# A change to a kernel

A Trainium2 kernel in raw Bass. Each change is traced through the code before it is run; then its result is given, and at the end why.

## The inputs

From the reference program:

~~~python
kernel_name = 'mk_adj_resnorm_d1_adj_r2_d5b27e'
_drawn_inputs = setup_inputs
def setup_inputs(seed: int=0):
    np.random.seed(seed)
    _w = jnp.asarray
    def _rec_inputs():
        import jax
        import jax.numpy as jnp
        _gk = jax.random.key(seed)
        x = -0.0001538 + 1 * jax.random.normal(jax.random.fold_in(_gk, 1), (128, 128, 384), jnp.float32)
        _a = jax.random.bernoulli(jax.random.fold_in(_gk, 2), 0.03125, (128, 128, 128))
        _a = jnp.logical_or(_a, jnp.eye(128, dtype=bool))
        adj = _a
        return (x, adj)
    x, adj = _rec_inputs()
    def _L0_gnn_setup():
        import jax, jax.numpy as jnp
        import numpy as np
        B, S, H = (4, 1024, 384)
        NUM_HEADS = 6
        HEAD_SIZE = H // NUM_HEADS
        NEG = -9000000000000000.0
        def _heads(x):
            b, s, _ = x.shape
            return x.reshape(b, s, NUM_HEADS, HEAD_SIZE).transpose(0, 2, 1, 3)
        key = jax.random.key(seed)
        ks = jax.random.split(key, 10)
        seq_inputs = jax.random.normal(ks[0], (B, S, H), dtype=jnp.float32)
        gm = jax.random.randint(ks[1], (B, S, S), 0, 2) > 0
        graph_mask = gm | jnp.eye(S, dtype=bool)[None]
        sc = 1.0 / np.sqrt(H)
        Wq = jax.random.normal(ks[2], (H, H), dtype=jnp.float32) * sc
        bq = jnp.zeros((H,), dtype=jnp.float32)
        Wk = jax.random.normal(ks[3], (H, H), dtype=jnp.float32) * sc
        bk = jnp.zeros((H,), dtype=jnp.float32)
        Wv = jax.random.normal(ks[4], (H, H), dtype=jnp.float32) * sc
        bv = jnp.zeros((H,), dtype=jnp.float32)
        Wf = jax.random.normal(ks[5], (H, H), dtype=jnp.float32) * sc
        bf = jnp.zeros((H,), dtype=jnp.float32)
        return {'seq_inputs': seq_inputs, 'Wq': Wq, 'bq': bq, 'Wk': Wk, 'bk': bk, 'Wv': Wv, 'bv': bv, 'Wf': Wf, 'bf': bf, 'graph_mask': graph_mask}
    _L0_gnn_all = _L0_gnn_setup()
    _L0_gnn_in = {k: v for k, v in _L0_gnn_all.items() if k in ('Wq', 'bq', 'Wk', 'bk', 'Wv', 'bv', 'Wf', 'bf')}
    del _L0_gnn_all
    return {'x': x, 'adj': adj, 'L0_gnn_Wq': _L0_gnn_in['Wq'], 'L0_gnn_bq': _L0_gnn_in['bq'], 'L0_gnn_Wk': _L0_gnn_in['Wk'], 'L0_gnn_bk': _L0_gnn_in['bk'], 'L0_gnn_Wv': _L0_gnn_in['Wv'], 'L0_gnn_bv': _L0_gnn_in['bv'], 'L0_gnn_Wf': _L0_gnn_in['Wf'], 'L0_gnn_bf': _L0_gnn_in['bf']}
def setup_inputs(seed=0):
    import zlib
    import numpy as np
    out = dict(_drawn_inputs(seed))
    spreads = {'L0_gnn_bq': (0.0, 0.1),
     'L0_gnn_bk': (0.0, 0.1),
     'L0_gnn_bv': (0.0, 0.1),
     'L0_gnn_bf': (0.0, 0.1)}
    factors = {}
    for name, (base, spread) in spreads.items():
        noise = np.random.default_rng([zlib.crc32(name.encode()), seed]).standard_normal(out[name].shape)
        drawn = base * np.exp(spread * noise) if base else spread * noise
        out[name] = jnp.asarray(drawn.astype(out[name].dtype))
    for name, factor in factors.items():
        out[name] = (out[name] * factor).astype(out[name].dtype)
    return out
~~~

## The kernel

This version passes the check below. Parts that the changes do not touch are left out, as marked.

~~~python
from contextlib import ExitStack
import concourse.bass as bass
from concourse import mybir
ALU = mybir.AluOpType
ACT = mybir.ActivationFunctionType
AX = mybir.AxisListType
F32 = mybir.dt.float32
F32R = mybir.dt.float32r
U8 = mybir.dt.uint8
P = 128
BATCH = 128
SEQ = 128
HID = 384
HEADS = 6
HEAD = HID // HEADS
KC = HID // P
MATS = HEADS // 2
GROUP = 4
SET = 2 * GROUP
GTOK = GROUP * SEQ
SETS = BATCH // SET
LAST = SETS - 1
BANK = 512
BLK = 32
BLOCKS = SEQ // BLK
# ... lines 26 to 31 left out
LATE = BATCH - 2 * SET
BY_SCALAR = tuple(range(LATE - GROUP, BATCH - 1))
# ... lines 34 to 38 left out
CTX_BANKS = ((2, 5, 6), (7, 0, 3))
WHOLE_BANKS = (1, 4)
# ... lines 41 to 47 stand in the diff
    value = (n + 1) * per
    if isinstance(value, int) and value <= 0:
        return
    eng.wait_ge(sem, value)
def run_steps(eng, step):
    for s in range(FIRST_LOOPED):
        step(s)
    with eng.Fori(FIRST_LOOPED, END_LOOPED) as i:
# ... lines 56 to 58 left out
def is_step(s, n):
    return isinstance(s, int) and s == n
def attention_block(nc, x, adj, wq, bq, wk, bk, wv, bv, wf, bf, out):
    ctx = ExitStack()
    with ctx:
        def sb(name, shape, dt=F32):
            return ctx.enter_context(nc.sbuf_tensor(name, shape, dt))
        def sem(name):
            return ctx.enter_context(nc.semaphore(name))
        x_in = sb("x_in", [P, SET, HID])
        x_blocks = sb("x_blocks", [P, KC, GROUP * BLOCKS, BLK])
        xT = sb("xT", [P, KC, GROUP, SEQ])
# ... lines 71 to 74 left out
        qT = sb("qT", [P, 2, MATS, GTOK])
        kT = sb("kT", [P, 2, MATS, GTOK])
        v_next = sb("v_next", [P, SET, HID])
# ... lines 78 to 84 left out
        p_turned = sb("p_turned", [P, 2, BLOCKS, HEADS, BLK])
        pT = sb("pT", [P, SET, BLOCKS, HEADS, BLK])
        p_out = nc.dram_tensor("p_out", (SET, P, HEADS * SEQ), F32).ap()
# ... lines 88 to 100 left out
        ident = sb("ident", [P, P])
# ... lines 102 to 104 left out
        bias_row = sb("bias_row", [P, HID])
        later = probs[:, GROUP:SET, :, :].rearrange("p e h k -> p (e h k)")
        bv_rows = later[:, 0:KC * HID].rearrange("p (c n) -> p c n", n=HID)
        bf_row = later[:, KC * HID:(KC + 1) * HID]
        ones = later[:, (KC + 1) * HID:(KC + 1) * HID + P]
        ones_hi, bv_hi, bv_lo = cT_lo[:, 0, 0:P], cT_hi[:, 1, 0:HID], cT_lo[:, 1, 0:HID]
        def ps(name, banks):
            return ctx.enter_context(nc.psum_tensor(name, [P, banks * BANK], F32))
        scores_ps = ps("scores_ps", 6)
        work_ps = [ps("work_ps0", 1), ps("work_ps1", 1)]
        def apart(eng):
            eng.nop(nofuse=True)
        def bank(b):
            return work_ps[b - 6][:, :] if b >= 6 else scores_ps[:, b * BANK:(b + 1) * BANK]
# ... lines 119 to 129 stand in the diff
                return bank(6 + e % 2)
            if is_step(s, LAST) and e >= GROUP:
                return bank(LAST_V_BANKS[e - GROUP])
            return bank(V_BANKS[e])
        def qk_bank(s, j):
            if is_step(s, 0):
                return bank(6 + j % 2)
            if is_step(s, 1) and j < HALVED:
                return bank(HALF_PAIRS[1][j % 2])
            return bank(WHOLE_BANKS[j % 2])
        bias_bank = bank(5)[:, 0:HID]
        def stats_slot(n, e):
            return n - LATE + SET if isinstance(n, int) and n >= LATE else e
# ... lines 143 to 152 stand in the diff
                return xT_hi[:, at, :, :], xT_lo[:, at, :, :]
            return cT_hi[:, :, :], cT_lo[:, :, :]
        def tokens(e, count=1):
            return slice(e % GROUP * SEQ, (e % GROUP + count) * SEQ)
        def chunks(ap):
            return ap[:, 0:HID].rearrange("p (c s) -> p c s", c=KC)
        def by_matmul(n):
            return isinstance(n, int) and n < GROUP
        def xT_source(e, n, count=1):
            return chunks(bank(e)) if by_matmul(n) else xT_slots(e, count)
        def xT_slots(e, count):
            first = e % GROUP
            return xT[:, :, first:first + count, :].rearrange("p k n s -> p k (n s)")
        x_loaded = [sem(f"x_loaded{n}") for n in range(SET)]
        late_x_loaded = [sem(f"late_x_loaded{n}") for n in range(3)]
        x_blocks_loaded = sem("x_blocks_loaded")
# ... lines 169 to 174 stand in the diff
        w_part_loaded = {m: [sem(f"w{m}_loaded{k}") for k in range(KC)] for m in "qkv"}
        qk_biases_loaded = sem("qk_biases_loaded")
# ... lines 177 to 181 left out
        ones_ready = sem("ones_ready")
# ... lines 183 to 187 left out
        scores_done = sem("scores_done")
        v_done = sem("v_done")
# ... lines 190 to 194 left out
        xT_split = sem("xT_split")
        x_turned = sem("x_turned")
        blocks_turned = sem("blocks_turned")
        max_found = sem("max_found")
        sum_inverted = sem("sum_inverted")
        y_added = sem("y_added")
        y_stats = sem("y_stats")
        y_aggr = sem("y_aggr")
        var_ready = sem("var_ready")
        cT_hi_ready = sem("cT_hi_ready")
# ... lines 205 to 210 stand in the diff
        masked_ready = sem("masked_ready")
        x_biased = sem("x_biased")
# ... lines 213 to 218 left out
        def halved(s):
            return not isinstance(s, int) or s >= 2
# ... lines 221 to 226 left out
        def job(j):
            mat, m = QK_JOBS[j % NJ]
            dst, col = (qT, bq_col) if mat == "q" else (kT, bk_col)
            return dst[:, j // NJ, m, :], col[:, m:m + 1]
        def ctx_count(s, half, m):
            return KC * (2 * s + half) + m + 1
        def load_weight_rows(eng, m, w, k):
            eng.dma_start(w_raw[m][:, k, :], w[k * P:(k + 1) * P, :]).then_inc(w_part_loaded[m][k], DMA)
        def load_weight_part(eng, m, w, k):
            cols = slice(k * P, (k + 1) * P)
            eng.dma_start(w_raw[m][:, :, cols], w[:, cols].rearrange("(c p) n -> p c n", p=P)
                          ).then_inc(w_part_loaded[m][k], DMA)
        def part(m, k):
            return (slice(k, k + 1), slice(0, HID)) if m == "v" else (slice(0, KC), slice(k * P, (k + 1) * P))
        def load_bias_column(eng, dst, b, loaded):
# ... lines 242 to 248 stand in the diff
                              p_out[e].rearrange("(a i) (b f) -> b i a f", a=BLOCKS, b=BLOCKS)[b]
                              ).then_inc(pT_landed[e], DMA)
        block = ctx.enter_context(nc.Block())
        @block.sync
        def _(sp):
            def load_x(s, e):
# ... lines 255 to 257 left out
                past(sp, y_stored[e], s - 1, per=DMA)
                sp.dma_start(x_in[:, e, :], x[bass.ds(n, 1), :, :].rearrange("b p d -> p (b d)")
                             ).then_inc(x_loaded[e], DMA)
# ... lines 261 to 268 stand in the diff
            def load_x_blocks(s, half, moves):
                n = s * SET + half * GROUP
# ... lines 271 to 273 left out
                for m in moves:
                    k, b = m // BLOCKS, m % BLOCKS
                    first = k * P + b * BLK
                    sp.dma_start(x_blocks[b * BLK:(b + 1) * BLK, k, :, :],
                                 rows[:, :, first:first + BLK]).then_inc(x_blocks_loaded, DMA)
            def load_adj(s, half):
                n = s * SET + half * GROUP
                past(sp, masked_ready, n - SET + GROUP - 1)
                sp.dma_start(adj_u8[:, half, :, :], adj[bass.ds(s * 2 * GROUP + half * GROUP, GROUP), :, :].rearrange("b q k -> q b k")
                             ).then_inc(adj_loaded[half], DMA)
            def wait_for_reads(s):
                for e in range(SET):
# ... lines 286 to 293 stand in the diff
                    sp.wait_ge(scalar_y_ready, BY_SCALAR.index(n) + 1)
                elif isinstance(n, int) and n == BATCH - 1:
# ... lines 296 to 298 left out
                sp.dma_start(out[bass.ds(n, 1), :, :].rearrange("b p d -> p (b d)"), x_slot(n, e)
                             ).then_inc(y_stored[e], DMA)
            def step(s):
                more = not isinstance(s, int) or s + 2 <= LAST
                if more:
                    load_x_blocks(s + 2, 0, range(KC * BLOCKS))
# ... lines 305 to 324 left out
                load_blocks(sp, s, 4)
                if more:
                    load_x_blocks(s + 2, 1, range(6, 12))
                store_blocks(s, 6)
                load_blocks(sp, s, 5)
                store_blocks(s, 7)
                for e in (6, 7):
                    load_blocks(sp, s, e)
# ... lines 333 to 336 left out
                    return
                for e in range(GROUP):
# ... lines 339 to 345 stand in the diff
                load_x(0, 0)
                load_weight_rows(sp, "v", wv, 1)
# ... lines 348 to 355 left out
                sp.dma_start(bf_row, bf.rearrange("(a n) -> a n", a=1).broadcast_to([P, HID])
                             ).then_inc(vf_biases_loaded, DMA)
                sp.dma_start(w_raw["f"][:, :, :], wf.rearrange("(c p) n -> p c n", p=P)).then_inc(wf_loaded, DMA)
                load_x_blocks(0, 1, range(KC * BLOCKS))
                load_adj(0, 0)
                load_adj(0, 1)
                load_x_blocks(1, 0, range(KC * BLOCKS))
                store_blocks(0, 0)
                load_x_blocks(1, 1, range(KC * BLOCKS))
                load_adj(1, 0)
                load_adj(1, 1)
                for e in range(1, GROUP):
                    store_blocks(0, e)
                    load_blocks(sp, 0, e - 1)
# ... lines 370 to 390 stand in the diff
                    store_y(s - 1, e)
# ... lines 392 to 396 left out
            for e in range(SET):
                sp.wait_ge(y_stored[e], DMA * SETS)
        @block.tensor
        def _(pe):
            def split_product(dst, pairs, done, n_chunks=KC):
                for k in range(n_chunks):
                    s_hi, s_lo, m_hi, m_lo = pairs(k)
                    nc.tensor.matmul(dst, s_hi, m_hi, start=k == 0, stop=False)
                    nc.tensor.matmul(dst, s_hi, m_lo, start=False, stop=False)
                    last = nc.tensor.matmul(dst, s_lo, m_hi, start=False, stop=k == n_chunks - 1)
                last.then_inc(done, 1)
            def wait_for_score_pair(s, half, pair):
                n = s * SET
                if half == 0:
                    if is_step(s, 0):
                        if pair == 0:
# ... lines 413 to 418 stand in the diff
                            pe.wait_ge(cT_split, ctx_count(s - 2, 1, KC - 1))
                        elif pair == 1:
                            past(pe, y_added, n - 2 * SET + 3)
                            past(pe, v_copied, n + 3)
                    elif pair == 0:
                        past(pe, y_added, n - SET - 2)
                    elif pair == 1:
                        past(pe, y_added, n - SET - 1)
                        past(pe, v_copied, n + 4)
                    else:
                        past(pe, v_copied, n + 6)
                elif is_step(s, 0):
                    past(pe, v_copied, (4, 6, 7)[pair])
                elif pair < 2:
# ... lines 433 to 437 left out
            def scores(s, half):
# ... lines 439 to 441 left out
                for e in range(half * GROUP, (half + 1) * GROUP):
                    for h in range(HEADS):
# ... lines 444 to 447 left out
                        last = nc.tensor.matmul(score_tile(e, h), qT[rows, half, h // 2, tokens(e)],
                                                kT[rows, half, h // 2, tokens(e)], start=True, stop=True)
# ... lines 450 to 456 stand in the diff
                                            v[:, e, h * HEAD:(h + 1) * HEAD], pT[:, e, :, h, :],
                                            start=True, stop=True)
                return last
            def ctx_group(s, half):
                n = (s + 1) * SET
                group = range(half * GROUP, (half + 1) * GROUP)
# ... lines 463 to 469 stand in the diff
                            past(pe, pT_landed[e], s, per=BLOCKS * DMA)
                            for m in range(KC):
                                last = ctx_matmuls(s, e, m)
                                if e == SET - 1:
                                    last.then_inc(ctx_done, 1)
                        return
# ... lines 476 to 483 stand in the diff
                        past(pe, max_found, n + (6 if half == 0 and m < 2 else 7))
                    for e in group:
                        last = ctx_matmuls(s, e, m)
                    last.then_inc(ctx_done, 1)
            def out_product(s, e):
                half = e // GROUP
                if is_step(s, 0) and e == 0:
                    pe.wait_ge(w_split["f"], KC)
                pe.wait_ge(cT_split, ctx_count(s, half, KC - 1))
                if is_step(s, LAST - 2) and e >= 6:
                    past(pe, max_found, LAST * SET + 1)
# ... lines 495 to 503 stand in the diff
                    past(pe, v_copied, (s + 2) * SET + 3)
                hi, lo = split_ctx_at(s, half)
                split_product(out_bank(s, e)[:, 0:HID], lambda k: (
                    hi[:, k, tokens(e)], lo[:, k, tokens(e)], w_hi["f"][:, k, :], w_lo["f"][:, k, :]), out_done)
            def qk_product(s, j):
# ... lines 509 to 512 left out
                past(pe, xT_split, s * SET + half * GROUP + GROUP - 1)
                if is_step(s, 0):
                    if j < 2:
                        pe.wait_ge(v_copied, GROUP - 1 + j)
# ... lines 517 to 529 left out
            def qk_halves(s, j):
# ... lines 531 to 539 left out
                for k in range(KC):
                    for w, moving in ((w_hi, xT_hi), (w_hi, xT_lo), (w_lo, xT_hi)):
                        for half in range(2):
                            rows = slice(half * HEAD, (half + 1) * HEAD)
                            last = nc.tensor.matmul(bank(HALF_PAIRS[j][half]), w[mat][rows, k, cols],
# ... lines 545 to 551 left out
            def v_product(s, e):
                n = s * SET + e
                past(pe, xT_split, n)
# ... lines 555 to 569 stand in the diff
                    past(pe, v_copied, n - 5)
                elif is_step(s, 1):
                    if e < GROUP:
                        past(pe, max_found, SET - 1)
                    else:
                        pe.wait_ge(qk_copied, copies(1, 2 * NJ - 2))
                else:
                    past(pe, y_added, (s - 2) * SET + (3 if e == 4 else e))
                split_product(v_bank(s, e)[:, 0:HID], v_operands(e), v_done)
            def first_v():
                pe.wait_ge(xT_hi_ready, 1)
                dst = v_bank(0, 0)[:, 0:HID]
                for k in range(KC):
# ... lines 583 to 586 left out
                    nc.tensor.matmul(dst, x_hi, v_lo, start=False, stop=False)
                    if k == 0:
                        pe.wait_ge(xT_split, 1)
                    last = nc.tensor.matmul(dst, x_lo, v_hi, start=False, stop=k == KC - 1)
                    if k == 0:
                        transpose_x(1)
                last.then_inc(v_done, 1)
            def transpose_x(e):
                pe.wait_ge(x_loaded[e], DMA)
                for k in range(KC):
                    last = nc.tensor.transpose(bank(e)[:, k * SEQ:(k + 1) * SEQ],
                                               x_in[:, e, k * P:(k + 1) * P], ident[:, :])
# ... lines 599 to 605 stand in the diff
                nc.tensor.matmul(bias_bank, ones_hi, bv_hi, start=True, stop=False)
                nc.tensor.matmul(bias_bank, ones_hi, bv_lo, start=False, stop=True).then_inc(bias_mm, 1)
            def step(s):
# ... lines 609 to 613 left out
                if halved(s + 1):
                    for j in (2, 3):
                        qk_halves(s + 1, j)
                    for half in range(2):
                        ctx_group(s - 1, half)
                for j in range(HALVED if halved(s + 1) else 0, 2 * NJ):
                    qk_product(s + 1, j)
                for half in range(1 if is_step(s, LAST - 1) else 2):
                    if not is_step(s, 0):
                        for e in range(half * GROUP, (half + 1) * GROUP):
                            out_product(s - 1, e)
                    for e in range(half * GROUP, (half + 1) * GROUP):
                        v_product(s + 1, e)
            def ending():
                scores(LAST, 0)
# ... lines 629 to 644 stand in the diff
                transpose_x(2)
                v_product(0, 1)
                transpose_x(3)
                v_product(0, 2)
                v_product(0, 3)
# ... lines 650 to 659 stand in the diff
            ending()
        @block.vector
        def _(dve):
# ... lines 663 to 666 left out
                                        w_hi[m][:, chunk, cols].bitcast(F32), ALU.subtract).then_inc(w_split[m], 1)
# ... lines 668 to 674 stand in the diff
                past(dve, x_blocks_loaded, 2 * s + e // GROUP - 1, per=KC * BLOCKS * DMA)
                past(dve, xT_split, n - GROUP + 1)
                nc.vector.transpose(xT_slots(e, 2),
                                    x_blocks[:, :, e % GROUP * BLOCKS:(e % GROUP + 2) * BLOCKS, :]
                                    .rearrange("p k t j -> p k (t j)")).then_inc(x_turned, 2)
            def split_x(s, e, count=2):
                n, half, tok = s * SET + e, e // GROUP, tokens(e, count)
                past(dve, xT_hi_ready, n + count - 1)
                nc.vector.tensor_tensor(xT_lo[:, half, :, tok], xT_source(e, n, count),
                                        xT_hi[:, half, :, tok].bitcast(F32), ALU.subtract
                                        ).then_inc(xT_split, count)
            def mask_and_max(s, e):
                n = s * SET + e
                past(dve, scores_done, n if e % GROUP == GROUP - 1 else n + 1)
# ... lines 689 to 691 left out
                for h in range(HEADS):
# ... lines 693 to 696 left out
                last.then_inc(max_found, 1)
            def sum_halves(s, j):
                dst, _ = job(j)
                dve.wait_ge(half_copied, sums(s, j))
# ... lines 701 to 708 stand in the diff
                n = s * SET + e
# ... lines 710 to 713 left out
            def add_residual(s, e):
                n = s * SET + e
                past(dve, out_done, n)
# ... lines 717 to 722 stand in the diff
                nc.vector.bn_stats(stats[:, e, :], x_slot(n, e)).then_inc(y_stats, 1)
            def join_parts(s, e):
                n = s * SET + e
                at = stats_slot(n, e)
                past(dve, y_stats, n)
                if at < SET:
                    past(dve, y_ready, n - SET)
                apart(dve)
                nc.vector.bn_aggr(mean_var[:, at, :], stats[:, e, :]).then_inc(y_aggr, 1)
            def add_eps(s, e, count=1):
                n = s * SET + e
                at = stats_slot(n, e)
                past(dve, y_aggr, n + count - 1)
                if count > 1:
                    nc.vector.tensor_scalar(scaled_mean[:, at:at + count, 0], mean_var[:, at:at + count, 0], -1.0,
                                            None, ALU.mult)
                nc.vector.tensor_scalar(var_eps[:, at:at + count, 0], mean_var[:, at:at + count, 1], EPS, None, ALU.add
                                        ).then_inc(var_ready, count)
# ... lines 741 to 744 left out
            def normalise_last():
                n, e = BATCH - 1, SET - 1
                at = stats_slot(n, e)
                dve.wait_ge(rstd_ready, BATCH)
# ... lines 749 to 804 left out
            def ending():
# ... lines 806 to 810 left out
                for e in (4, 5):
                    add_residual(s - 2, e)
                turn_blocks(s, 0)
                invert_sums(s, 1)
                for e in (6, 7):
                    add_residual(s - 2, e)
                find_parts(s - 2, 4)
                mask_and_max(s, 4)
                turn_blocks(s, 1)
                invert_sums(s, 2)
                for e in (5, 6):
                    mask_and_max(s, e)
# ... lines 823 to 859 stand in the diff
                find_parts(s - 1, 4)
# ... lines 861 to 875 stand in the diff
                add_eps(s, 4)
                for e in (5, 6, 7):
                    add_residual(s, e)
                    find_stats(s, e)
                normalise_last()
            def beginning():
# ... lines 882 to 893 left out
                dve.wait_ge(wf_loaded, DMA)
                dve.wait_ge(vf_biases_loaded, 2 * DMA)
# ... lines 896 to 932 left out
        def _(act):
            load_weight_rows(act, "v", wv, 0)
            load_weight_rows(act, "v", wv, 2)
            def round_weight(m, k):
                act.wait_ge(w_part_loaded[m][k], DMA)
                cols = slice(k * P, (k + 1) * P)
                nc.scalar.copy(w_hi[m][:, :, cols], w_raw[m][:, :, cols]).then_inc(w_hi_ready[m], 1)
            def round_x(s, e, count=2):
# ... lines 941 to 943 left out
                else:
                    past(act, x_turned, n - GROUP + count - 1)
                    past(act, v_done, n - SET + count - 1)
                    if is_step(s, 1) and e < GROUP:
                        act.wait_ge(qk_done, NJ)
                nc.scalar.copy(xT_hi[:, e // GROUP, :, tokens(e, count)], xT_source(e, n, count)
                               ).then_inc(xT_hi_ready, count)
            def round_ctx(s, half, m):
                act.wait_ge(ctx_done, ctx_count(s, half, m))
                if half and isinstance(s, int) and s >= LAST - 1:
                    past(act, v_done, BATCH - 1 if s == LAST else LAST * SET + GROUP - 1)
                elif is_step(s, LAST):
# ... lines 956 to 962 stand in the diff
                for h in range(first, end):
                    last = nc.scalar.activation(probs[:, e, h, :], probs[:, e, h, :], ACT.Exp,
                                                bias=neg_max[:, e, h:h + 1], scale=-1.0,
                                                accum_out=row_sum[:, e, h:h + 1])
                if end == HEADS:
                    last.then_inc(exp_done, 1)
            def half_exps(s, q):
                exps(s, q // 2, q % 2 * MATS, (q % 2 + 1) * MATS)
            def copy_v(s, e):
                n = s * SET + e
                past(act, v_done, n)
                past(act, v_moved, n - SET)
                nc.scalar.copy(v_next[:, e, :], v_bank(s, e)[:, 0:HID]).then_inc(v_copied, 1)
            def move_v(s):
                past(act, ctx_done, s * 2 * KC - 1)
                past(act, v_copied, s * SET + SET - 1)
                for e in range(0, SET, 2):
                    nc.scalar.copy(v_sb[:, e:e + 2, :], v_next[:, e:e + 2, :]).then_inc(v_moved, 2)
            def copy_qk(s, j):
                dst, col = job(j)
# ... lines 983 to 990 left out
            def step(s):
# ... lines 992 to 1034 left out
                for e in range(GROUP):
                    copy_v(s + 1, e)
# ... lines 1037 to 1039 left out
                if not is_step(s, LAST - 1):
                    for e in range(GROUP, SET):
                        copy_v(s + 1, e)
            def normalise_late(n):
                at = stats_slot(n, n % SET)
                act.wait_ge(mean_scaled, BY_SCALAR.index(n) + 1)
                nc.scalar.activation(x_slot(n, n % SET), x_slot(n, n % SET), ACT.Identity,
                                     bias=scaled_mean[:, at, :], scale=rstd[:, at, :]).then_inc(scalar_y_ready, 1)
            def ending():
# ... lines 1049 to 1072 stand in the diff
                load_weight_part(act, "q", wq, 0)
                load_weight_part(act, "q", wq, 1)
# ... lines 1075 to 1077 left out
                copy_v(0, 0)
                round_x(0, 3, 1)
                copy_v(0, 1)
# ... lines 1081 to 1083 left out
                copy_v(0, 2)
                round_weight("k", 1)
                round_weight("k", 2)
                copy_v(0, 3)
                round_weight("q", 2)
                act.wait_ge(qk_biases_loaded, 2 * DMA)
                for j in range(NJ):
                    copy_qk(0, j)
                    if j == 1:
                        act.wait_ge(bv_scaled, KC)
# ... lines 1094 to 1106 stand in the diff
                copy_v(0, 7)
            beginning()
            run_steps(act, step)
# ... lines 1110 to 1121 stand in the diff
                for k in range(KC):
                    chunk, cols = part(m, k)
                    if m == "v":
                        pool.wait_ge(w_part_loaded["v"][k], DMA)
                    else:
                        pool.wait_ge(wf_loaded, DMA)
# ... lines 1128 to 1130 left out
            def make_mask_bias(s, e):
                n = s * SET + e
                past(pool, adj_loaded[e // GROUP], s, per=DMA)
                past(pool, max_found, n - SET)
# ... lines 1135 to 1137 left out
            def add_bias(s, e):
                n = s * SET + e
                if isinstance(n, int) and n >= BATCH - 3 * GROUP:
                    pool.wait_ge(late_x_loaded[n // GROUP - 2 * SETS + 3], GROUP * DMA)
                else:
                    past(pool, x_loaded[e], s, per=DMA)
                if by_matmul(n):
                    pool.wait_ge(xT_done, GROUP)
                nc.gpsimd.tensor_tensor(x_slot(n, e), x_slot(n, e), bias_row[:, :], ALU.add).then_inc(x_biased, 1)
# ... lines 1147 to 1162 left out
            def normalise_probs(s, e):
                pool.wait_ge(sum_inverted, s * SET + e + 1)
                nc.gpsimd.tensor_tensor(probs[:, e, :, :], probs[:, e, :, :],
                                        inv_sum[:, e, :].unsqueeze(2).broadcast_to([P, HEADS, SEQ]), ALU.mult
                                        ).then_inc(probs_ready, 1)
# ... lines 1168 to 1204 left out
                                        ALU.mult).then_inc(mean_scaled, GROUP)
            def ending():
# ... lines 1207 to 1219 stand in the diff
                    add_bias(s, e)
                scale_means(s - 1, 0)
                for e in range(GROUP, SET):
                    add_bias(s, e)
# ... lines 1224 to 1246 left out
~~~

## The check

Each version is built for the chip and then run in the instruction-level simulator with its race detector on. The run must end, and the outputs must be finite and agree with the reference within bounds. A version can fail by a data race, a semaphore race, a deadlock, NaN or inf, wrong values, a read of memory that it has not written, or a refusal by the build. The simulator fills memory that was never written with NaN and refuses most reads of bytes that still belong to an earlier tile.

## Change 1, to the kernel above

~~~diff
--- before.py
+++ after.py
@@ -41,7 +41,10 @@
 OUT_BANKS = (2, 5, 6, 1, 7, 0, 3, 4)
 V_BANKS = (2, 5, 6, 4, 1, 2, 5, 6)
 LAST_BUT_TWO_OUT_BANKS = (7, 6, 0, 3)
-LAST_V_BANKS = (0, 3, 1, 4)
+LAST_V_BANKS = (0, 3, 0, 3)
+LATE_CTX_BANKS = ((1, 4, 2), (5, 6, 7))
+LAST_BUT_ONE_OUT_BANKS = (1, 4, 2, 0, 5, 6, 7, 3)
+LAST_OUT_BANKS = (0, 3, 1, 4, 2, 5, 6, 7)
 WARM_UPS = (10, 4)
 DMA = 16
 def past(eng, sem, n, per=1):
@@ -119,11 +122,16 @@
         def score_tile(e, h):
             t = e % GROUP * MATS + h // 2
             return bank(SCORE_PAIRS[e // GROUP][t // 4][h % 2])[:, t % 4 * SEQ:(t % 4 + 1) * SEQ]
-        def ctx_bank(half, m):
-            return bank(CTX_BANKS[half][m])
+        def ctx_bank(s, half, m):
+            late = isinstance(s, int) and s >= LAST - 1
+            return bank((LATE_CTX_BANKS if late else CTX_BANKS)[half][m])
         def out_bank(s, e):
             if is_step(s, LAST - 2) and e >= GROUP:
                 return bank(LAST_BUT_TWO_OUT_BANKS[e - GROUP])
+            if is_step(s, LAST - 1):
+                return bank(LAST_BUT_ONE_OUT_BANKS[e])
+            if is_step(s, LAST):
+                return bank(LAST_OUT_BANKS[e])
             return bank(OUT_BANKS[e])
         def v_bank(s, e):
             if is_step(s, 0) and e < GROUP:
@@ -143,10 +151,16 @@
         def x_slot(n, e):
             if isinstance(n, int) and n >= BATCH - 3 * GROUP:
                 place = (x_blocks[:, :, :, :].rearrange("p k t j -> p (k t j)"),
-                         qT[:, 1, :, :].rearrange("p m t -> p (m t)"),
-                         kT[:, 1, :, :].rearrange("p m t -> p (m t)"))[n // GROUP - 2 * SETS + 3]
+                         xT[:, :, :, :].rearrange("p k n s -> p (k n s)"),
+                         qT[:, 0, :, :].rearrange("p m t -> p (m t)"))[n // GROUP - 2 * SETS + 3]
                 return place[:, e % GROUP * HID:(e % GROUP + 1) * HID]
             return x_in[:, e, :]
+        def turned(s, e):
+            if is_step(s, LAST) and 2 <= e < 6:
+                place = qT if e < GROUP else kT
+                return place[:, 1, :, :].rearrange("p m t -> p (m t)").rearrange(
+                    "p (t b h j) -> p t b h j", t=2, b=BLOCKS, h=HEADS)[:, e % 2, :, :, :]
+            return p_turned[:, e % 2, :, :, :]
         def split_ctx_at(s, half):
             if half and isinstance(s, int) and s >= LAST - 1:
                 at = s - LAST + 1
@@ -169,6 +183,7 @@
         adj_loaded = [sem(f"adj_loaded{n}") for n in range(2)]
         y_stored = [sem(f"y_stored{n}") for n in range(SET)]
         p_stored = [sem(f"p_stored{n}") for n in range(2)]
+        last_p_stored = [sem(f"last_p_stored{n}") for n in range(SET)]
         pT_landed = [sem(f"pT_landed{n}") for n in range(SET)]
         v_moved = sem("v_moved")
         wf_loaded = sem("wf_loaded")
@@ -205,6 +220,7 @@
         xT_hi_ready = sem("xT_hi_ready")
         exp_done = sem("exp_done")
         v_copied = sem("v_copied")
+        last_v_copied = sem("last_v_copied")
         qk_copied = sem("qk_copied")
         half_copied = sem("half_copied")
         qk_summed = sem("qk_summed")
@@ -242,7 +258,10 @@
             eng.dma_start(dst[:, :], b.rearrange("(c p) -> p c", p=P), allow_slow_non_contiguous=True
                           ).then_inc(loaded, DMA)
         def load_blocks(eng, s, e):
-            past(eng, p_stored[e % 2], s * GROUP + e // 2, per=DMA)
+            if is_step(s, LAST):
+                eng.wait_ge(last_p_stored[e], DMA)
+            else:
+                past(eng, p_stored[e % 2], s * GROUP + e // 2, per=DMA)
             past(eng, ctx_done, ctx_count(s - 1, e // GROUP, KC - 1) - 1)
             for b in range(BLOCKS):
                 eng.dma_start(pT[b * BLK:(b + 1) * BLK, e, :, :, :].rearrange("i a h j -> i a (h j)"),
@@ -261,8 +280,10 @@
             def load_late_x(group):
                 if group == 0:
                     sp.wait_ge(x_turned, BATCH - GROUP)
+                elif group == 1:
+                    sp.wait_ge(xT_split, BATCH)
                 else:
-                    sp.wait_ge(scores_done, BATCH)
+                    sp.wait_ge(scores_done, BATCH - GROUP)
                 for e in range(GROUP):
                     n = BATCH - (3 - group) * GROUP + e
                     sp.dma_start(x_slot(n, n % SET), x[n]).then_inc(late_x_loaded[group], DMA)
@@ -286,8 +307,8 @@
                     past(sp, pT_landed[e], s, per=BLOCKS * DMA)
             def store_blocks(s, e):
                 past(sp, blocks_turned, s * SET + e)
-                sp.dma_start(p_out[e], p_turned[:, e % 2, :, :, :].rearrange("p b h j -> p (b h j)")
-                             ).then_inc(p_stored[e % 2], DMA)
+                stored = last_p_stored[e] if is_step(s, LAST) else p_stored[e % 2]
+                sp.dma_start(p_out[e], turned(s, e).rearrange("p b h j -> p (b h j)")).then_inc(stored, DMA)
             def store_y(s, e):
                 n = s * SET + e
                 if isinstance(n, int) and n in BY_SCALAR:
@@ -339,7 +360,9 @@
                     store_y(s - 1, e)
                 for e in range(GROUP):
                     load_x(s, e)
-                if not is_step(s, LAST - 1):
+                if is_step(s, LAST - 1):
+                    load_late_x(1)
+                else:
                     for e in range(GROUP, SET):
                         store_y(s - 1, e)
             def beginning():
@@ -370,21 +393,23 @@
                 load_blocks(sp, 0, GROUP - 1)
             def ending():
                 s = LAST
+                load_late_x(2)
                 wait_for_reads(s - 1)
                 for e in (0, 1):
                     store_blocks(s, e)
-                for group in (1, 2):
-                    load_late_x(group)
+                load_blocks(sp, s, 0)
                 for e in (2, 3):
                     store_blocks(s, e)
-                load_blocks(sp, s, 0)
-                for e in (4, 5):
-                    store_blocks(s, e)
-                for e in (1, 2, 4):
+                load_blocks(sp, s, 1)
+                store_blocks(s, 4)
+                load_blocks(sp, s, 2)
+                store_blocks(s, 5)
+                for e in (3, 4):
                     load_blocks(sp, s, e)
                 for e in (6, 7):
                     store_blocks(s, e)
-                load_blocks(sp, s, 6)
+                for e in (6, 7):
+                    load_blocks(sp, s, e)
                 for e in range(GROUP, SET):
                     store_y(s - 2, e)
                 for e in range(SET):
@@ -413,6 +438,7 @@
                             pe.wait_ge(xT_split, GROUP)
                         elif pair == 2:
                             pe.wait_ge(bias_row_ready, 1)
+                            past(pe, v_copied, GROUP)
                         return
                     if is_step(s, LAST):
                         if pair == 0:
@@ -450,7 +476,7 @@
                     last.then_inc(scores_done, 1)
             def ctx_matmuls(s, e, m):
                 v = v_next if is_step(s, LAST) else v_sb
-                dst = ctx_bank(e // GROUP, m)
+                dst = ctx_bank(s, e // GROUP, m)
                 for half in range(2):
                     h = 2 * m + half
                     last = nc.tensor.matmul(dst[half * HEAD:(half + 1) * HEAD, tokens(e)],
@@ -463,7 +489,8 @@
                 if half == 0 and not is_step(s, LAST):
                     past(pe, v_moved, s * SET + SET - 1)
                 elif is_step(s, LAST):
-                    past(pe, v_copied, BATCH - 1)
+                    past(pe, v_copied, BATCH - 3)
+                    pe.wait_ge(last_v_copied, 2)
                     past(pe, y_added, s * SET - (SET - 2 if half == 0 else 2))
                     if half:
                         for e in group:
@@ -476,8 +503,8 @@
                 for e in group:
                     past(pe, pT_landed[e], s, per=BLOCKS * DMA)
                 for m in range(KC):
-                    if is_step(s, LAST - 1) and half and m:
-                        past(pe, v_copied, n + 3 + m)
+                    if is_step(s, LAST - 1):
+                        past(pe, max_found, n + (5, 5, 6, 6, 7, 7)[half * KC + m])
                     elif half and m:
                         pe.wait_ge(qk_summed, sums(s + 2, 2))
                     elif not is_step(s, LAST):
@@ -495,9 +522,9 @@
                 elif is_step(s, LAST - 2) and e >= GROUP:
                     past(pe, v_copied, LAST * SET + 2)
                 elif is_step(s, LAST - 1) and e in (3, 7):
-                    past(pe, v_copied, LAST * SET + (6 if e == 3 else 7))
+                    pe.wait_ge(last_v_copied, 1 if e == 3 else 2)
                 elif is_step(s, LAST):
-                    past(pe, y_added, s * SET - SET + (3 if e < GROUP else 7))
+                    past(pe, y_added, s * SET - SET + (3 if e == 0 else 7))
                 elif e == 3:
                     pe.wait_ge(qk_copied, copies(s + 2, 2 * NJ - 2))
                 elif e == 7:
@@ -555,15 +582,17 @@
                 if is_step(s, 0):
                     if e < GROUP:
                         past(pe, v_copied, e - 2)
+                    elif e == GROUP:
+                        pass
                     elif e < SET - 1:
-                        past(pe, max_found, 2 if e == GROUP else 3)
+                        past(pe, max_found, 3)
                     else:
                         pe.wait_ge(qk_copied, copies(0, 2 * NJ - 2))
                 elif is_step(s, LAST) and e >= GROUP:
                     if e < 6:
                         past(pe, y_added, (LAST - 2) * SET + e + 2)
                     else:
-                        past(pe, max_found, LAST * SET + 5)
+                        past(pe, v_copied, n - 2)
                 elif e == 3:
                     pe.wait_ge(qk_copied, copies(s, 2 * NJ - 1))
                 elif e > 4:
@@ -599,7 +628,7 @@
                 last.then_inc(xT_done, 1)
             def warm_up(n):
                 for _ in range(n):
-                    nc.tensor.transpose(work_ps[1][:, 0:P], ident[:, :], ident[:, :])
+                    nc.tensor.matmul(work_ps[1][:, 0:P], ones, ones, start=True, stop=True)
             def bias_product():
                 pe.wait_ge(bv_split, 1)
                 pe.wait_ge(ones_ready, 2)
@@ -629,16 +658,22 @@
                 for e in range(GROUP, SET):
                     out_product(LAST - 2, e)
                 scores(LAST, 1)
-                for e in range(GROUP, SET):
+                for e in (4, 5):
                     v_product(LAST, e)
-                for s in (LAST - 1, LAST):
-                    for half in range(2):
-                        ctx_group(s, half)
-                    for e in range(SET):
-                        out_product(s, e)
+                for half in range(2):
+                    ctx_group(LAST - 1, half)
+                for e in (6, 7):
+                    v_product(LAST, e)
+                for e in range(SET):
+                    out_product(LAST - 1, e)
+                for half in range(2):
+                    ctx_group(LAST, half)
+                for e in range(SET):
+                    out_product(LAST, e)
             def beginning():
+                pe.wait_ge(ones_ready, 1)
+                warm_up(WARM_UPS[0])
                 pe.wait_ge(ident_ready, 2)
-                warm_up(WARM_UPS[0])
                 transpose_x(0)
                 warm_up(WARM_UPS[1])
                 first_v()
@@ -650,10 +685,11 @@
                 for j in range(NJ):
                     qk_product(0, j)
                 bias_product()
+                v_product(0, 4)
                 scores(0, 0)
                 for j in range(NJ, 2 * NJ):
                     qk_product(0, j)
-                for e in range(GROUP, SET):
+                for e in range(5, SET):
                     v_product(0, e)
             beginning()
             run_steps(pe, step)
@@ -668,7 +704,7 @@
             def split_ctx(s, half, m):
                 hi, lo = split_ctx_at(s, half)
                 dve.wait_ge(cT_hi_ready, ctx_count(s, half, m))
-                nc.vector.tensor_tensor(lo[:, m, :], ctx_bank(half, m), hi[:, m, :].bitcast(F32),
+                nc.vector.tensor_tensor(lo[:, m, :], ctx_bank(s, half, m), hi[:, m, :].bitcast(F32),
                                         ALU.subtract).then_inc(cT_split, 1)
             def turn_x(s, e):
                 n = s * SET + e
@@ -701,8 +737,13 @@
                 nc.vector.tensor_tensor(dst, bank(HALF_PAIRS[j][1]), dst, ALU.add).then_inc(qk_summed, 1)
             def turn_blocks(s, e):
                 past(dve, probs_ready, s * SET + e)
-                past(dve, p_stored[e % 2], s * GROUP + e // 2 - 1, per=DMA)
-                nc.vector.transpose(p_turned[:, e % 2, :, :, :].rearrange("p b h j -> p h b j"),
+                if is_step(s, LAST) and 2 <= e < 6:
+                    dve.wait_ge(scores_done, BATCH)
+                elif is_step(s, LAST) and e >= 6:
+                    dve.wait_ge(last_p_stored[e % 2], DMA)
+                else:
+                    past(dve, p_stored[e % 2], s * GROUP + e // 2 - 1, per=DMA)
+                nc.vector.transpose(turned(s, e).rearrange("p b h j -> p h b j"),
                                     probs[:, e, :, :].rearrange("p h (b k) -> p h b k", b=BLOCKS)
                                     ).then_inc(blocks_turned, 1)
             def invert_sums(s, e, count=1):
@@ -717,6 +758,10 @@
                 past(dve, x_biased, n)
                 nc.vector.tensor_tensor(x_slot(n, e), out_bank(s, e)[:, 0:HID], x_slot(n, e), ALU.add
                                         ).then_inc(y_added, 1)
+            def copy_last_v(e):
+                past(dve, v_done, LAST * SET + e)
+                past(dve, v_moved, (LAST - 1) * SET + e)
+                nc.vector.tensor_copy(v_next[:, e, :], v_bank(LAST, e)[:, 0:HID]).then_inc(last_v_copied, 1)
             def find_parts(s, e):
                 n = s * SET + e
                 past(dve, y_added, n)
@@ -823,37 +868,37 @@
                 invert_sums(s, 3)
                 mask_and_max(s, 7)
                 invert_sums(s, 4)
-                for e in (2, 3):
+                for e in (2, 3, 4):
                     turn_blocks(s, e)
-                find_parts(s - 2, 5)
-                join_parts(s - 2, 4)
-                find_parts(s - 2, 6)
                 invert_sums(s, 5)
                 for m in range(KC):
                     split_ctx(s - 1, 0, m)
-                for e in (4, 5):
-                    turn_blocks(s, e)
+                copy_last_v(6)
+                turn_blocks(s, 5)
                 invert_sums(s, 6)
-                find_parts(s - 2, 7)
-                for e in (5, 6, 7):
-                    join_parts(s - 2, e)
-                add_eps(s - 2, GROUP, GROUP)
+                copy_last_v(7)
+                find_parts(s - 2, 5)
+                join_parts(s - 2, 4)
+                turn_blocks(s, 6)
                 invert_sums(s, 7)
-                add_residual(s - 1, 0)
                 for m in range(KC):
                     split_ctx(s - 1, 1, m)
+                turn_blocks(s, 7)
+                for e in range(3):
+                    add_residual(s - 1, e)
                 for e in (6, 7):
-                    turn_blocks(s, e)
-                add_residual(s - 1, 1)
-                add_residual(s - 1, 2)
+                    find_parts(s - 2, e)
+                    join_parts(s - 2, e - 1)
+                add_residual(s - 1, 3)
+                join_parts(s - 2, 7)
+                add_eps(s - 2, GROUP, GROUP)
                 find_parts(s - 1, 0)
                 for e in (1, 2, 3):
                     find_parts(s - 1, e)
                     join_parts(s - 1, e - 1)
-                    add_residual(s - 1, e + 2)
+                    add_residual(s - 1, e + 3)
                 join_parts(s - 1, 3)
                 add_eps(s - 1, 0, GROUP)
-                add_residual(s - 1, 6)
                 for m in range(KC):
                     split_ctx(s, 0, m)
                 add_residual(s - 1, 7)
@@ -861,15 +906,15 @@
                 for e in (5, 6, 7):
                     find_parts(s - 1, e)
                     join_parts(s - 1, e - 1)
-                add_residual(s, 0)
+                for m in range(KC):
+                    split_ctx(s, 1, m)
                 join_parts(s - 1, 7)
                 add_eps(s - 1, GROUP, GROUP)
+                add_residual(s, 0)
                 find_parts(s, 0)
-                for m in range(KC):
-                    split_ctx(s, 1, m)
                 for e in range(1, 5):
+                    add_residual(s, e)
                     join_parts(s, e - 1)
-                    add_residual(s, e)
                     add_eps(s, e - 1)
                     find_parts(s, e)
                 join_parts(s, 4)
@@ -956,7 +1001,7 @@
                     past(act, out_done, s * SET - GROUP - 1)
                 else:
                     past(act, out_done, s * SET + half * GROUP - 1)
-                nc.scalar.copy(split_ctx_at(s, half)[0][:, m, :], ctx_bank(half, m)).then_inc(cT_hi_ready, 1)
+                nc.scalar.copy(split_ctx_at(s, half)[0][:, m, :], ctx_bank(s, half, m)).then_inc(cT_hi_ready, 1)
             def exps(s, e, first=0, end=HEADS):
                 if first == 0:
                     past(act, max_found, s * SET + e)
@@ -1049,24 +1094,26 @@
                 s = LAST
                 for e in range(GROUP):
                     exps(s, e)
-                for q in range(GROUP):
+                for q in (0, 1):
                     copy_v(s, GROUP + q)
                     half_exps(s, SET + q)
+                exps(s, 5)
                 for m in range(KC):
                     round_ctx(s - 1, 0, m)
                 for e in (6, 7):
                     exps(s, e)
                 for m in range(KC):
                     round_ctx(s - 1, 1, m)
-                for e in (3, 5, 7):
-                    load_blocks(act, s, e)
-                for m in range(KC):
-                    round_ctx(s, 0, m)
+                load_blocks(act, s, 5)
                 for n in BY_SCALAR[:GROUP]:
                     normalise_late(n)
                 for m in range(KC):
+                    round_ctx(s, 0, m)
+                for n in BY_SCALAR[GROUP:2 * GROUP]:
+                    normalise_late(n)
+                for m in range(KC):
                     round_ctx(s, 1, m)
-                for n in BY_SCALAR[GROUP:]:
+                for n in BY_SCALAR[2 * GROUP:]:
                     normalise_late(n)
             def beginning():
                 round_x(0, 0, 1)
@@ -1094,13 +1141,13 @@
                         nc.scalar.copy(bv_hi, bv_rows[:, KC - 1, :]).then_inc(bv_hi_ready, 1)
                     if j in (3, 4):
                         round_x(0, 2 * j - 2)
+                copy_v(0, 4)
                 for q in range(NJ):
                     half_exps(0, q)
                     copy_qk(0, NJ + q)
                 for q in (6, 7):
                     half_exps(0, q)
-                for e in (4, 5):
-                    copy_v(0, e)
+                copy_v(0, 5)
                 round_x(1, 0)
                 copy_v(0, 6)
                 round_x(1, 2)
@@ -1110,12 +1157,12 @@
             ending()
         @block.gpsimd
         def _(pool):
+            nc.gpsimd.memset(ones, 1.0).then_inc(ones_ready, 1)
             nc.gpsimd.memset(minus_half[:, :], -0.5).then_inc(half_ready, 1)
             nc.gpsimd.memset(ident[:, :], 0.0).then_inc(ident_ready, 1)
             pool.wait_ge(ident_ready, 1)
             nc.gpsimd.affine_select(out=ident[:, :], in_=ident[:, :], compare_op=ALU.not_equal, fill=1.0,
                                     base=0, pattern=[[-1, P]], channel_multiplier=1).then_inc(ident_ready, 1)
-            nc.gpsimd.memset(ones, 1.0).then_inc(ones_ready, 1)
             pool.wait_ge(ones_ready, 1)
             nc.gpsimd.tensor_copy(ones_hi, ones).then_inc(ones_ready, 1)
             for m in "vf":
@@ -1207,13 +1254,13 @@
                 s = LAST
                 for e in range(GROUP + 1):
                     normalise_probs(s, e)
-                add_bias(s - 1, 0)
                 normalise_probs(s, 5)
-                for e in (1, 2, 3):
+                for e in (0, 1):
                     add_bias(s - 1, e)
-                for e in (6, 7):
-                    normalise_probs(s, e)
-                for e in range(GROUP, SET):
+                normalise_probs(s, 6)
+                add_bias(s - 1, 2)
+                normalise_probs(s, 7)
+                for e in range(3, SET):
                     add_bias(s - 1, e)
                 scale_means(s - 2, GROUP)
                 for e in range(GROUP):
~~~

### Trace

1. The hunks in order.
 - Bank tables: `LAST_V_BANKS` becomes (0,3,0,3); new `LATE_CTX_BANKS`, `LAST_BUT_ONE_OUT_BANKS`, `LAST_OUT_BANKS`; `ctx_bank` gains `s`.
 - `x_slot`: late group 1 (n 120..123) moves to `xT`, group 2 (124..127) to `qT[:,0]`. `turned()` puts turned blocks 2..5 of the last step in `qT[:,1]` and `kT[:,1]`.
 - New semaphores `last_p_stored[8]` and `last_v_copied`; `load_blocks`, `store_blocks` and `turn_blocks` use the first.
 - `load_late_x` waits change, and its calls move.
 - PE: score pair 2 of step 0 also waits on `v_copied`; `ctx_group`, `out_product`, `v_product` waits change; warm-up becomes a matmul of `ones`; `v_product(0, 4)` moves earlier.
 - DVE `ending` is reordered and gains `copy_last_v(6)` and `(7)`.
 - ACT `ending` and `beginning` are reordered; Pool issues memset `ones` first and reorders `add_bias`.

2. Constants: SETS=16, LAST=15, BATCH=128, LATE=112, `BY_SCALAR` = 108..126. `x_slot` places group 0 = 116..119, group 1 = 120..123, group 2 = 124..127. Each place needs 4*384 = 1536 floats. `xT` holds 3*4*128 = 1536, and `qT[:,0]` holds 3*512 = 1536. `turned` splits 1536 as t=2, b=4, h=6, j=32: 2*768 = 1536. Shapes agree.

3. Does `xT` still hold live data when group 1 loads? `sp.wait_ge(xT_split, BATCH)`: the readers of `xT` are `round_x` and `split_x`. `split_x` waits on `xT_hi_ready`, so a count of 128 covers both. It is issued in step LAST-1; step 14 prepares step 15's x, so the count is reached inside step 14 on DVE without needing SP. The later `load_late_x(2)` waits `scores_done` 124, meaning the half-0 scores of step 15 are done. Among the scores, `qT[:,0]` is read by half 0 only (`qT[rows, half, ...]`). That closes.

4. `turned` for e=2..5 waits `scores_done` 128, so half-1 scores have finished reading `qT[:,1]` and `kT[:,1]`. Is there a cycle? DVE before `turn_blocks(s,2)` does `mask_and_max(s,7)`, which waits n for e=7, so `scores_done` is already 128. No stall.

5. Stored semaphores in step 15. e=0,1: `past(p_stored[e%2], 60 + 0 - 1)` asks 60*16, the stores of steps 0..14 (4 per parity each). e=6,7 wait `last_p_stored[0]`, `[1]`, since `p_turned` slots 0 and 1 were last used by blocks 0 and 1. Reuse is right. `p_out[e]` DRAM: a store of step 15 must follow the step 14 loads; `wait_for_reads(s - 1)` stands before them. `load_blocks` waits `last_p_stored[e]` 16, one increment each. Loads: SP 0,1,2,3,4,6,7 and ACT 5; eight in total, each once.

6. SP order: store 0,1, load 0, store 2,3, load 1, store 4, load 2, store 5, load 3,4, store 6,7. `load_blocks` also waits `ctx_done` at `ctx_count(14, e//4, 2) - 1`: for half 0 this is 3*28+3, for half 1 3*29+3, less one through the plus one in `past`. So load 4 on SP waits for `ctx_group(14, 1)` to finish. `store_blocks(6)` follows it. DVE `turn_blocks(s,6)` does not need SP beyond `last_p_stored[0]`; turn 7 needs `last_p_stored[1]`; both stores come earlier.

7. Does `ctx_group(14,1)` depend on something behind SP? Over its two halves `ctx_group` of step 14 waits `max_found` n+5,5,6,6,7,7 with n = 15*8 = 120, so values up to 128, satisfied after `mask_and_max(s,7)`. `pT_landed` of step 14 is earlier. For half 0, m=0 writes bank 1, m=1 bank 4, m=2 bank 2.

8. Banks across the late ctx: (1,4,2) and (5,6,7). Score tiles of step 15 occupy `SCORE_PAIRS`, whose definition is left out. `scores_ps` has banks 0..5, and the printed waits are max 6, 6, 7 for half 0 and 7, 8, 8 for half 1. Half-1 scores cover 12 tiles per parity, so three pairs of four. Max of image 125 (wait 126) frees tiles t=0..5, i.e. pair 0 and half of pair 1; image 126 (wait 127) frees t up to 8, pair 1; image 127 frees pair 2. If half-1 pairs include banks 1,4 first, 2,5 next, 6,7 last, the waits match. The v banks 0,3 then lie apart. The old `LAST_V_BANKS` waits with `max_found` LAST*8+5 for banks 1,4 (e=6,7) agree with pair 0 = (1,4) freed by max 126. Consistent.

9. Bank 2 for m=2 half 0 waits `max_found` 127; bank 5 for half 1 m=0 also 127; banks 6,7 wait 128. Matches pairs (1,4), (2,5), (6,7). Earlier out and v users of those banks predate the scores that were written there.

10. v products of step 15: e=4,5 to banks 0,3 wait `y_added` (13*8+e+2): e=4 waits 111, image 110 (e=6, bank 0 under `LAST_BUT_TWO_OUT_BANKS` = 7,6,0,3); e=5 waits 112, e=7 in bank 3. Right. e=6,7 wait `past(v_copied, n-2)`: n=126 asks 125 copies, image 124; n=127 asks 126. ACT copies 4 and 5 with q in (0,1). That closes.

11. `copy_last_v(6)`: waits `v_done` 127, and `v_moved` (14*8+6)+1 = 119, rounded to 120 by increments of 2. `v_copied` ends at 126. `ctx_group(15)` waits `past(v_copied, 125)` = 126 and `last_v_copied` 2. Other waits beyond 126 on `v_copied`: `move_v(15)` would wait 128, but v_next is used directly for step 15; `wait_for_score_pair` uses for LAST are n + 3. `round_ctx` uses `v_done`, 127+1. Fine.

12. Cycle test on `copy_last_v(6)`. DVE waits `v_done` 127, needing PE past both ctx groups of step 14. PE's half 1 needs `max_found` 128, given before. DVE before it does `split_ctx(14, 0, m)`, which needs ACT `round_ctx(14, 0, m)`. ACT precedes it with exps and half exps, needing only max, and with `copy_v` 4 and 5, whose v products PE issues before the ctx groups. `round_ctx(14,0)` waits `out_done` 14*8, from step 13's outputs, issued before. `round_ctx(14,1)` waits `past(v_done, 123)`: `split_ctx_at` uses `xT_hi` slots; v of 120..123 done. For step 14 half 1 the slot is at = 0, so `xT_hi[:,0]`. No cycle.

13. But `invert_sums(s,5)` precedes, needing `exp_done` 126, from ACT `exps(5)`, ahead of round_ctx. `invert_sums(6)` after copy needs exps 6. Pool: `normalise_probs` 5, then `add_bias(s-1,0)`. `turn_blocks(5)` needs `normalise_probs(5)`. `turn_blocks(6)` needs `normalise_probs(6)`, behind `add_bias(14,0..1)`, images 112, 113 in `x_in`, loaded in step 14 after `store_y(13,e)`. Those stores wait on y of 104..107, produced by step-14-side work. `turn_blocks(7)` sits behind `add_bias(14,2)`, similar.

14. Out banks of step 14: (1,4,2,0,5,6,7,3). e=0 in bank 1 overwrites ctx half 0 m=0, read by ACT and DVE; `cT_split` count for (14,0,2) closes it. e=4..7 after half 1's split. e=3 bank 0 waits `last_v_copied` 1 (image 126, bank 0); e=7 bank 3 waits 2. Bank 0 by e=6. Correct.

15. Ctx of step 15 half 0 into (1,4,2) waits `past(y_added, 120-6)` = 115, images to 114 (e=0..2, banks 1,4,2). DVE adds e=0,1,2 early. Half 1 to (5,6,7) waits 119, image 118 (e=4,5,6). DVE adds 3, then e+3 = 4,5,6 before `split_ctx(15,0)`. No cycle: add 7 follows those splits, and of PE's work needs out 7.

16. Out of step 15: (0,3,1,4,2,5,6,7). e=0 bank 0 waits y_added 112+3+1 = 116, image 115 in bank 0. e≥1 wait 120, image 119 in bank 3. Banks 1,4,2 follow `cT_split` of half 0; e=4 bank 2 too; 5,6,7 after half 1's split. DVE reaches `add_residual(s-1,7)` before splitting half 1, so e=1's wait is met. The DVE order splits (15,1) before `add_residual(15,0)`; PE issues `ctx_group(15,1)` before out 0. ACT `round_ctx(15,1)` follows `normalise_late` of `BY_SCALAR[4:8]`, images 112..115, whose means come from `add_eps(s-1,0,4)` on DVE, before `split_ctx(15,0)`. Pool `scale_means` and `add_bias` orders hold: `scale_means(14,0)` precedes `add_bias(15, 4..)`. `round_ctx(15,0)` follows 108..111, needing `add_eps(13,4,4)`, earlier on DVE. No cycle.

17. ACT `load_blocks(5)` needs store 5 and follows `round_ctx(14,1)`. SP store 5 sits behind `load_blocks(2)`, whose ctx wait is met. Closed. `pT` landing count per e is 4*16 per step, unchanged.

18. Beginning: `ones_ready` 1 now comes from memset `ones`, and `bias_product` waits 2 for `ones_hi`. The warm-up reads `ones` as F32 on both operands, inside `probs`; written before. It writes bank 7, unread there; `warm_up(4)` follows `transpose_x(0)` in bank 0. Pool's `wait_ge(ones_ready, 1)` is now met by the memset, and the only other increment follows it.

19. `v_product(0,4)` has no bank wait. `v_bank(0,4)` = `V_BANKS[4]` = bank 1. Earlier user of bank 1: `transpose_x(1)`, whose readers `round_x` and `split_x` for image 1 precede `xT_split` 2, while v_product(0,4) waits `xT_split` past 4 = 5. Image 1's split is included. Then score pair 2 waits `past(v_copied, 4)` = 5. Half 0 of step 15 in steps 8 and 10 leaves 0,3 for half 0; if half 0's last pair is (1,4), this wait guards bank 1, and `bias_bank` 5 keeps its own wait. ACT `copy_v(0,4)` precedes `half_exps(0)`, so nothing blocks it: it needs `v_done` 5, and `xT_split` 5 needs `round_x(0,4)` at j=3, before. DVE's `beginning` lines are left out; `split_x(0,4)` coming before the masks is required for `qk_product(0,3)` onwards as well, through waits of `xT_split` 8.

20. `qk_product(0, 0)` waits `v_copied` 4 and 5 for j=0,1: `past(pe, v_copied, GROUP - 1 + j)` appears to be `pe.wait_ge(v_copied, 3 + j)`, values 3 and 4. Both precede `copy_v(0,4)` and are met.

21. Semaphore count: nine are added to a listing of named semaphores below the 256 on the core, of which some are reserved. `store_y` for the late slots uses `x_slot` consistently. Late x in `xT` is written after step 15's `turn_x`; group 1's `add_bias` waits `late_x_loaded` 4*16.

22. Nothing traced fails. The riskiest accesses are bank 1 in step 0, closed by `xT_split` 5 and the added `v_copied` wait, and the late `qT`/`kT` reuse, closed by `scores_done` 128. The left-out `SCORE_PAIRS` and DVE beginning keep some doubt. The forecast is a pass.

Verdict before the run: it passes the check (chance of passing: 72 in 100).

### Result

The version failed with a data race.

~~~text
PsumBankConflict: PSUM bank conflict (core 0): Activation READ(scores_ps) and the earlier PE WRITE(scores_ps) both use PSUM bank 1, partitions 0-31, and nothing orders them: the earlier instruction is PE instruction #136 and engine Activation is only synchronized with PE instructions through #127.
Prior Instruction I-1107 :  PE Matmult out=[dt.float32@scores_ps_set+512:[[3072, 128], [1, 128]]] in=[dt.float32@kT_set+640:[[3072, 64], [1, 128]], dt.float32@qT_set+640:[[3072, 64], [1, 128]]] start_tensor_calc=True stop_tensor_calc=True tile_size=(64, 128) tile_position=(0, 0) 
Current Instruction I-4714 : ACT TensorCopy wait:S[v_done]>=5 out=[dt.float32@v_next_set+1536:[[3072, 128], [1, 384]]] in=[dt.float32@scores_ps_set+512:[[3072, 128], [1, 384]]]  update:S[v_copied]++1
~~~

## Trying a fix

The message sets the read by `copy_v(0, 4)` in bank 1 against PE instruction #136. That matmul's operand offset 640 is 512+128: half 0, m=1, image 1, rows from 0, so h=2. `score_tile` gives t=1*3+1=4: pair 1, not pair 2. The awaited `v_done` of 5 covers PE through #127; nine score matmuls later comes #136. The change moved `v_product(0, 4)` ahead of `scores(0, 0)`, but put `past(pe, v_copied, GROUP)` under `pair == 2`. Step 19 made that wait's guard depend on an unverified last pair. A repair can make PE wait for five copies before pair 1; moving the wait keeps the early product. Half 1's reuse of bank 1 stays behind `max_found` 4, awaited by `v_product(0, 5)`.

~~~diff
--- before.py
+++ after.py
@@ -437,7 +437,8 @@
                         if pair == 0:
                             pe.wait_ge(xT_split, GROUP)
+                        elif pair == 1:
+                            past(pe, v_copied, GROUP)
                         elif pair == 2:
                             pe.wait_ge(bias_row_ready, 1)
-                            past(pe, v_copied, GROUP)
                         return
                     if is_step(s, LAST):
~~~

The fifth `v_copied` increment now precedes the first score in bank 1, and pair 2 inherits it by queue order. A risk to weigh is a cycle: `copy_v(0, 4)` stands behind `round_x(0, 6)`, while `mask_and_max(0, 0)` needs two images' scores. It would deadlock if the left-out vector beginning masks before `turn_x(0, 6)`; it likely turns first. A hidden fault in the much reordered ending weighs more, but the printed bank and slot waits there hold. Chance of passing: 77 in 100.

The patched version passed the check.

The pass confirms that five copies awaited before pair 1 cure the race without a deadlock. The feared cycle rested on a guess at the left-out vector `beginning`. The call of `wait_for_score_pair` in `scores` stands in left-out lines too, so that the moved wait comes before the first score of pair 1 rests on this pass and not on printed code. No chip ran the patched version. The early product stays; what goes is the overlap of pair 1's scores with `copy_v(0, 4)`, while pair 0's may still run beside it. The reordered ending passed only as a whole; none of its hunks was tested alone.

## Why change 1 failed

The deciding rule: the last read of a bank must be ordered, by a wait on it or on a later compute instruction or drain of its engine, directly or through other engines, before the first write by another engine that reuses the bank in the same 32-partition quadrant. Before the change, `v_product(0, 4)` stood after `scores(0, 0)` and waited for image 2's mask. The Trainium skill's PSUM page says a TensorE write and a ScalarE read of one bank and quadrant together raise an error and return wrong data, so a chip is exposed to harm too (not run).

The trace in hindsight. Step 19 went wrong: "if half 0's last pair is (1,4), this wait guards bank 1". The condition was never tested. Step 22 then falsely called bank 1 "closed by `xT_split` 5 and the added `v_copied` wait", and put the remaining doubt down to the left-out `SCORE_PAIRS` and DVE beginning.

`SCORE_PAIRS` is not printed, but printed waits point to pairs 1 and 2 of half 0, and the message sets the first tile of pair 1 in bank 1. In the general branch pair 1 waits `past(pe, y_added, n - SET - 1)`, an e=7 output in `OUT_BANKS[7]` = 4, and `past(pe, v_copied, n + 4)`, image e=4 in `V_BANKS[4]` = 1. So pair 1 is (1,4). Pair 2 waits `n + 6`, bank 5, with bank 2 copied just before. The removed `max_found, 2 if e == GROUP` agreed: once images 0 to 2 are masked, t=0 to 8 are free, and so all of pair 1, which is t=4 to 7.

Step 19's sentence that "steps 8 and 10" leave banks 0 and 3 for half 0 establishes nothing about pair order. Step 20 first states values 4 and 5 for a plain `wait_ge`; its corrected 3 and 4 are right. Step 19 also errs where it says that `qk_product(0, 3)` onwards waits for `xT_split` 8: job 3 is a half 0 job, whose printed wait asks for 4, and the jobs from `NJ` on, which ask for 8, stand after `scores(0, 0)`, so they did not require `split_x(0, 4)` to come before the masks.

To carry over. When a product is moved ahead of the writes that reuse its PSUM bank, work out from tile indices and the neighbouring waits which write reaches that bank first, and check that the new wait stands before that one.
